# A change to a kernel

A Trainium2 kernel in raw Bass for eight cores. Each change is traced through the code before it is run; then its result is given, and at the end why.

## The inputs

From the reference program:

~~~python
kernel_name = 'mk_audio_tower_d1_tok_audfeat1024_r4_edd173'
~~~

The reference program's inputs, by name, type and shape, before any split over the cores:

~~~text
x: float32 [128, 250, 256]
L0_tok_w: float32 [256, 256]
L0_attn_time_maa_x: float32 [256]
L0_attn_time_maa_wkvrg: float32 [5, 256]
L0_attn_tm_w1: float32 [256, 160]
L0_attn_tm_w2: float32 [5, 32, 256]
L0_attn_time_decay: float32 [256]
L0_attn_td_w1: float32 [256, 64]
L0_attn_td_w2: float32 [64, 256]
L0_attn_time_faaaa: float32 [16, 16]
L0_attn_Wr: float32 [256, 256]
L0_attn_Wk: float32 [256, 256]
L0_attn_Wv: float32 [256, 256]
L0_attn_Wg: float32 [256, 256]
L0_attn_Wo: float32 [256, 256]
L0_attn_ln_w: float32 [256]
L0_attn_ln_b: float32 [256]
L0_ffn_combine_weights: float32 [2048, 8]
L0_ffn_top_idx: int32 [512, 8]
L0_ffn_W1: float32 [8, 256, 1024]
L0_ffn_b1: float32 [8, 1024]
L0_ffn_W2: float32 [8, 1024, 256]
L0_ffn_b2: float32 [8, 256]
~~~

## The kernel

This version passes the check below. Parts that the changes do not touch are left out, as marked.

~~~python
from contextlib import ExitStack
import concourse.bass as bass
from concourse import mybir
F32 = mybir.dt.float32
I32 = mybir.dt.int32
BF16 = mybir.dt.bfloat16
ALU = mybir.AluOpType
ACT = mybir.ActivationFunctionType
AX_X = mybir.AxisListType.X
P = 128
C = 256
NC = C // P
T = 125
B = 128
NCORES = 8
BL = B // NCORES
EPS = 1e-5
SIZES = (4, 4, 4, 4)
NG = len(SIZES)
assert sum(SIZES) == BL
STARTS = tuple(sum(SIZES[:g]) * T for g in range(NG))
GB = max(SIZES)
GT = GB * T
K = 16
HEADS = P // K
LORA = 32
NMIX = 5
DW = 64
UNITS = NC * K
BATCH = 4
BATCHES = UNITS // BATCH
QUAD = 32
VREP_RING, RING, RS_RING = 6, 4, 10
PADS, MADE = 3, 6
E, CAP, FF, NTOK = 8, 512, 1024, 2048
NF = FF // P
TPE = CAP // P
HALVES = 2
NH = NF // HALVES
W_RING = 2 * HALVES
EARLY = 5
MOE = "moe"
MSEQ = -(-NTOK // T)
MFULL = MSEQ // NCORES
MT = MFULL * T + NTOK - (MSEQ - 1) * T
MTILES = -(-MT // P)
PLACES = 104
PASSES = -(-MT // PLACES)
assert PLACES <= P
assert MSEQ == NCORES * MFULL + 1 and MT <= STARTS[NG - 2]
COL = {"maa_x": 0, "maa": NC, "decay": NC * 6, "u": NC * 7, "ln_w": NC * 8, "ln_b": NC * 9}
NPAR = NC * 10
AHEAD_SLOT = {"tok0": 0, "tok1": 1, "mean": 4, "var": 7}
AHEAD_STEP = {"gate": 3, "cent": 5, "xn": 9, "sx": 10, "xxx": 11}
DIFF_STEP = 26
FRONT_SLOT = {"m": 12, "m4": 13, "td": 20, "ww0": 23, "ww1": 23, "v0": 18, "v1": 19, "k0": 21, "k1": 22, "r0": 24, "r1": 25,
              **{f"delta{f}{c}": (17, 16, 15, 20, 23)[f] for f in range(NMIX) for c in range(NC)}}
ADD_TURN = {2: 1, 1: 2, 3: 3, 4: 4}
MIX_PART = {2: 0, 1: 1, 0: 2, 3: 0, 4: 1}
MIX_AFTER = {3: "v1", 4: "k1"}
LOAD_STEP = 10
GATE_SLOT = {"g0": 1, "g1": 2}
RUK_SLOT = {"ruk0": 3, "ruk1": 8}
TABLE_SLOTS = {**{(n, u): name for n in range(NG) for u, name in ((7, "exp"), (12, "tanh"), (22, "exp"), (31, "tanh"))},
               (NG - 1, 4): "gelu", (NG - 1, 8): "exp", (NG - 1, 12): "gelu", (NG - 1, 28): "gelu",
               (NG, 4): "gelu", (NG, 9): "exp", (NG, 11): "gelu", (NG, 27): "exp", (NG, 29): "gelu", (NG + 1, 8): "exp"}
SCAN_SLOT = {"var0": 27}
TAIL_SLOT = {"var1": 9, "out0": 18, "out1": 20}
TAKE_0, TAKE_1 = 23, 7
YLAG = 5
FRONT_BANKS, TAIL_BANKS = 4, 1
NORM_WALK = 2
NORM_SLOT = {"mean": 22, "var": 25, "turn0": 28, "turn1": 29, "turn2": 30}
EXPERT_AT = [(n * UNITS + u) for n, u in ((NG - 1, 4), (NG - 1, 13), (NG - 1, 19), (NG, 4), (NG, 11), (NG, 16), (NG, 21), (NG, 26))]
PICK_LAG, GATHER_LAG, HALF_LAG, OUT_LAG = -4, -2, 2, 4
LISTS_SLOT, SPREAD_SLOT = 4, 0
SCATTER_SLOT = {6: (0, 1), 10: (2, 3, 4), 14: (5, 6, 7)}
LAST_WALK = NG + 1
def walks():
    def at(g):
        return g if 0 <= g < NG else None
    return [(at(s + 1), at(s + 1), at(s), at(s - 1)) for s in range(-1, NG + 1)]
def due(n, u, lag):
    return [e for e in range(E) if EXPERT_AT[e] + lag == n * UNITS + u]
def pe_uses(kind):
    uses = []
    for n, (ahead, front, scan, tail) in enumerate(walks()):
        stages = {"front": [(front, FRONT_SLOT), (ahead, AHEAD_SLOT), (scan, GATE_SLOT)],
                  "tail": [(tail, TAIL_SLOT), (scan, RUK_SLOT), (scan, SCAN_SLOT)]}[kind]
        uses += ((n, slot, order, use, g) for order, (g, slots) in enumerate(stages) if g is not None
                       for use, slot in slots.items())
        if kind == "front" and n == NORM_WALK:
            uses += [(n, slot, 3, use, MOE) for use, slot in NORM_SLOT.items()]
    if kind == "front":
        for e in range(PASSES * E):
            for order, (use, lag) in enumerate((("gather", GATHER_LAG), ("h0_", 0), ("h1_", HALF_LAG), ("o", OUT_LAG))):
                if e < E:
                    uses.append((*divmod(EXPERT_AT[e] + lag, UNITS), 4 + order, f"{use}{e}", MOE))
                else:
                    uses.append((len(walks()), e, 4 + order, f"{use}{e}", MOE))
    uses.sort()
    return [(n, slot, use, g) for n, slot, _, use, g in uses]
FRONT_TURN = {(use, g): n for n, (_, _, use, g) in enumerate(pe_uses("front"))}
TAIL_TURN = {(use, g): n for n, (_, _, use, g) in enumerate(pe_uses("tail"))}
def value_of(u):
    return u % BATCH * (K // BATCH) + u % K // BATCH
def lora_rows(f):
    first = f * LORA if f < NMIX - 1 else (f - 1) * LORA
    return slice(first, first + LORA)
def wait(eng, sem, value):
    if value > 0:
        eng.wait_ge(sem, value)
def tower(nc, d):
    with ExitStack() as ctx:
        def sb(name, shape, dt=F32):
            return ctx.enter_context(nc.sbuf_tensor(name, shape, dt))
        def ps(name):
            return ctx.enter_context(nc.psum_tensor(name, [P, 512], F32))
        def sem(name):
            return ctx.enter_context(nc.semaphore(name))
        w_tok, w_r, w_k, w_v, w_g, w_o = (sb(n, [P, NC, C]) for n in ("w_tok", "w_r", "w_k", "w_v", "w_g", "w_o"))
        tm_w1 = sb("tm_w1", [P, NC, NMIX * LORA])
        tm_w2 = sb("tm_w2", [P, NMIX, C])
        td_w1 = sb("td_w1", [P, NC, P])
        td_w2 = sb("td_w2", [P, C])
        head_u = sb("head_u", [P, NC, P])
        head_mean = sb("head_mean", [P, P])
        head_to_value = sb("head_to_value", [P, P])
        value_sum = sb("value_sum", [P, K // BATCH, QUAD])
        w_v_sum = sb("w_v_sum", [P, NC * NC, HEADS])
        mean_w = sb("mean_w", [P, P])
        eps4 = sb("eps4", [P, 1])
        eps1 = sb("eps1", [P, 1])
        ahead_buf = sb("ahead_buf", [P, 4 * NC * GT])
        def ahead_part(first, chunks):
            return ahead_buf[:, first * GT:(first + chunks) * GT].rearrange("p (c n) -> p c n", n=GT)
        x_in = ahead_part(0, 2 * NC)
        diff, h2 = x_in[:, 0:NC], x_in[:, NC:2 * NC]
        th = cent = ahead_part(2 * NC, NC)
        sq_xxx = ahead_part(3 * NC, NC)
        h_res = sb("h_res", [P, 3, NC, GT])
        rstd = sb("rstd", [P, GT])
        xn = sb("xn", [P, NC, GB, T + 1])
        sx = sb("sx", [P, NC, GT])
        m_buf = sb("m_buf", [P, 3 * GT])
        m_a, m_b, td_h = (m_buf[:, n * GT:(n + 1) * GT] for n in range(3))
        mixed = sb("mixed", [P, 3, NC, GT])
        rk = m_buf[:, 0:NC * GT].rearrange("p (c n) -> p c n", n=GT)
        w_s = sb("w_s", [P, NC, GB, T])
        k_s = sb("k_s", [P, NC, GT])
        r_s = sb("r_s", [P, 2, NC, GB, T])
        v_f = sb("v_f", [P, NC, GT])
        gate = sb("gate", [P, 2, NC, GT])
        y_now = sb("y_now", [P, NC, GT])
        vrep = sb("vrep", [P, VREP_RING, GT])
        kv = sb("kv", [P, GT])
        state = sb("state", [P, RING, GT + 1])
        rs = sb("rs", [P, RS_RING, GT])
        y = sb("y", [P, NC, GT])
        y_sq = sb("y_sq", [P, NC, GT])
        params = sb("params", [P, NPAR])
        ident = sb("ident", [P, P])
        slots = sb("slots", [P, P])
        slot_col = sb("slot_col", [P, 1])
        b1 = sb("b1", [P, E, NF])
        b2 = sb("b2", [E, C])
        h_moe = sb("h_moe", [P, NC, MT])
        idx = sb("idx", [P, E * TPE], I32)
        idx_f = sb("idx_f", [P, E * TPE])
        row_of = sb("row_of", [P, E, E], BF16)
        pos8 = sb("pos8", [E, MT])
        scale8 = sb("scale8", [E, MT])
        pos_t = sb("pos_t", [P, MTILES, E])
        most8 = sb("most8", [E, 1])
        most = sb("most", [1, 1])
        overflow = sb("overflow", [1, 1], I32)
        x_rows = sb("x_rows", [P, MTILES, C])
        weights = sb("weights", [P, W_RING, 2 * NC * FF // HALVES])
        hid = sb("hid", [P, NF, PLACES])
        x_got = sb("x_got", [P, 2, NC * PLACES])
        pick = sb("pick", [P, 2, MTILES, PLACES])
        o_rows = sb("o_rows", [P, E, C])
        flat_weights = weights[:].rearrange("p s n -> p (s n)")
        same = flat_weights[:, 0:E * TPE * MT // 2].bitcast(BF16).rearrange("p (t n) -> p t n", n=MT)
        flat_gate = gate[:].rearrange("p a c n -> p (a c n)")
        ids = flat_gate[:, 0:MT]
        own_w, present, places, ones8 = (flat_gate[0:E, (n + 1) * MT:(n + 2) * MT] for n in range(4))
        moe_cent, moe_sq, moe_xn = (weights[:, W_RING - 1, n * NC * MT:(n + 1) * NC * MT]
                                    .rearrange("p (c n) -> p c n", n=MT) for n in range(3))
        W_PART = NC * FF // HALVES
        w1 = weights[:, :, 0:W_PART].rearrange("p s (c f) -> p s c f", c=NC)
        w2 = weights[:, :, W_PART:2 * W_PART].rearrange("p s (n c) -> p s n c", c=C)
        flat_xn, flat_sx = xn[:].rearrange("p c b t -> p (c b t)"), sx[:].rearrange("p c n -> p (c n)")
        wide = [(ahead_buf, n * 2 * MT) for n in range(E - 2)] + [(flat_xn, 0), (flat_sx, 0)]
        scale_wide = [part[:, at:at + MT] for part, at in wide]
        pos_wide = [part[:, at + MT:at + 2 * MT] for part, at in wide]
        spread = mixed[:].rearrange("p f c n -> p (f c n)")[:, 0:E * MT].rearrange("p (e n) -> p e n", n=MT)
        front_bank = [ps(f"front{n}") for n in range(FRONT_BANKS)]
        tail_bank = [ps(f"tail{n}") for n in range(TAIL_BANKS)]
        y_ps = ps("y_ps")
        w_ps = ps("w_ps")
        k_ps = ps("k_ps")
        sum_banks = (w_ps, k_ps)
        params_ready = sem("params_ready")
        lists_ready = sem("lists_ready")
        biases_ready = sem("biases_ready")
        picks_made = sem("picks_made")
        same_ready = sem("same_ready")
        counted = sem("counted")
        count_step = sem("count_step")
        pos_ready = sem("pos_ready")
        turned = sem("turned")
        turned_read = sem("turned_read")
        flag_ready = sem("flag_ready")
        moe_squared = sem("moe_squared")
        moe_rstd_ready = sem("moe_rstd_ready")
        moe_xn_ready = sem("moe_xn_ready")
        w_loaded = [sem(f"w_loaded{n}") for n in range(W_RING)]
        pick_ready = sem("pick_ready")
        rows_zeroed = sem("rows_zeroed")
        lists_wide = [sem(f"lists_wide{n}") for n in range(E)]
        spread_made = sem("spread_made")
        outputs_padded = sem("outputs_padded")
        scattered = sem("scattered")
        places_moved = sem("places_moved")
        moe_summed = sem("moe_summed")
        moe_stored = sem("moe_stored")
        tok_ready = sem("tok_ready")
        small_ready = sem("small_ready")
        big_ready = sem("big_ready")
        zeroed = sem("zeroed")
        made = sem("made")
        w_v_summed = sem("w_v_summed")
        w_v_ready = sem("w_v_ready")
        front_filled = [sem(f"front_filled{n}") for n in range(FRONT_BANKS)]
        front_read = [sem(f"front_read{n}") for n in range(FRONT_BANKS)]
        tail_filled = [sem(f"tail_filled{n}") for n in range(TAIL_BANKS)]
        tail_read = [sem(f"tail_read{n}") for n in range(TAIL_BANKS)]
        x_loaded = sem("x_loaded")
        diff_ready = sem("diff_ready")
        gated = sem("gated")
        h_ready = sem("h_ready")
        res_ready = sem("res_ready")
        squared = sem("squared")
        rstd_ready = sem("rstd_ready")
        xn_ready = sem("xn_ready")
        sx_ready = sem("sx_ready")
# ... lines 248 to 269 left out
        def place(use, g):
            if (use, g) in FRONT_TURN:
                turn, n = divmod(FRONT_TURN[use, g], FRONT_BANKS)
                return front_bank[n], turn, front_filled[n], front_read[n]
            turn, n = divmod(TAIL_TURN[use, g], TAIL_BANKS)
            return tail_bank[n], turn, tail_filled[n], tail_read[n]
        def bank_of(use, g):
            return place(use, g)[0]
        def read_sem(use, g):
            return place(use, g)[3]
        def free(eng, use, g):
            _, turn, _, read = place(use, g)
            wait(eng, read, turn)
        def filled(eng, use, g):
            _, turn, fill, _ = place(use, g)
            wait(eng, fill, turn + 1)
        def was_read(eng, use, g):
            _, turn, _, read = place(use, g)
            wait(eng, read, turn + 1)
        def cols(g):
            return MT if g == MOE else SIZES[g] * T
        def by_seq(ap):
            return ap.rearrange("p (b t) -> p b t", t=T)
        def moe_cols(g):
            return min(max(MT - STARTS[g], 0), cols(g))
        def stores(count):
            return sum(moe_cols(g) < cols(g) for g in range(max(count, 0)))
        def rows_of(j):
            return min(P, MT - j * P)
        def load_unit(eng, unit):
            e, half = divmod(unit, HALVES)
            for part in range(2):
                eng.dma_start(weights[:, unit % W_RING, part * W_PART:(part + 1) * W_PART],
                              d["W"][e % E, half, :, part * W_PART:(part + 1) * W_PART]) \
                    .then_inc(w_loaded[unit % W_RING], 16)
        def load_lists(eng, e):
            for to, source in ((scale_wide, scale8), (pos_wide, pos8)):
                eng.dma_start(to[e % E], source[e % E:e % E + 1, :].unsqueeze(1).to_broadcast([1, P, MT])) \
                    .then_inc(lists_wide[e % E], 16)
        def if_overflow(engine):
            engine.wait_ge(flag_ready, 1)
            return engine.If(engine.value_load(overflow[0:1, 0:1], min_val=0, max_val=1) > 0)
        block = ctx.enter_context(nc.Block())
        def each_slot(eng_slot):
            for n, stages in enumerate(walks()):
                for u in range(UNITS):
                    eng_slot(n, u, *stages)
        def load_x(eng, g):
            eng.dma_start(x_in[:, :, 0:cols(g)], x_dram[:, :, STARTS[g]:STARTS[g] + cols(g)]).then_inc(x_loaded, 16)
        def load_square(eng, tile, name, done):
            eng.dma_start(tile[:], d[name].rearrange("(c p) n -> p c n", p=P)).then_inc(done, 16)
        SMALL = 1 + NMIX + 2 + 4
        def x_f(f):
            return mixed[:, MIX_PART[f]]
        def make_diff(engine, g):
            engine.tensor_tensor(diff[:, :, 0:cols(g)], x_in[:, 0:NC, 0:cols(g)], x_in[:, NC:2 * NC, 0:cols(g)],
                                 ALU.subtract).then_inc(diff_ready, 1)
        def make_sx(engine, g):
            for c in range(NC):
                last = engine.tensor_tensor(by_seq(sx[:, c, 0:cols(g)]), xn[:, c, 0:SIZES[g], 0:T],
                                            xn[:, c, 0:SIZES[g], 1:T + 1], ALU.subtract)
            last.then_inc(sx_ready, 1)
# ... lines 332 to 350 left out
            def spread_values(u, g):
                c, v = u // K, value_of(u)
                if u % K == 0:
                    sp.wait_ge(v_stored[g % 2][c], 16 * (g // 2 + 1))
                wait(sp, kv_ready, g * UNITS + u - VREP_RING + 1)
                rows = d["v_rows"][g % 2, c, v * HEADS:(v + 1) * HEADS, 0:cols(g)]
                at = (g * UNITS + u) % VREP_RING
                sp.dma_start(vrep[:, at, 0:cols(g)], rows.unsqueeze(0).to_broadcast([K, HEADS, cols(g)])) \
                    .then_inc(vrep_loaded[at], 16)
# ... lines 360 to 381 left out
        def _(pe):
            pe.wait_ge(made, MADE)
            pe.wait_ge(tok_ready, 16)
            def dense(use, g, weights, moving):
                bank, _, fill, _ = place(use, g)
                free(pe, use, g)
                for i in range(NC):
                    last = nc.tensor.matmul(bank[:, 0:cols(g)], weights(i), moving(i)[:, 0:cols(g)],
                                            start=(i == 0), stop=(i == NC - 1))
                last.then_inc(fill, 1)
            def single(use, g, weights, moving):
                bank, _, fill, _ = place(use, g)
                free(pe, use, g)
                nc.tensor.matmul(bank[:, 0:cols(g)], weights, moving[:, 0:cols(g)], start=True, stop=True) \
                    .then_inc(fill, 1)
            def choose_rows():
                pe.wait_ge(picks_made, E + 1)
                for t in range(E * TPE):
                    if t % TPE == 0:
                        pe.wait_ge(same_ready, t // TPE + 1)
                    last = nc.tensor.matmul(y_ps[0:E, 0:MT], row_of[:, t // TPE, :], same[:, t, :],
                                            start=(t == 0), stop=(t == E * TPE - 1))
                last.then_inc(counted, 1)
            def turn_places():
                pe.wait_ge(pos_ready, 1)
                for j in range(MTILES):
                    rows = slice(j * P, j * P + rows_of(j))
                    nc.tensor.transpose(y_ps[0:rows_of(j), j * E:(j + 1) * E], pos8[:, rows], ident[0:E, 0:E])
                at = MTILES * E
                nc.tensor.transpose(y_ps[0:1, at:at + E], most8[:], ident[0:E, 0:E]).then_inc(turned, 1)
# ... lines 412 to 414 left out
                    for group in range(NG):
                        if moe_cols(group):
                            was_read(pe, "out0", group)
                            was_read(pe, "out1", group)
                    dense(use, g, lambda i: mean_w[:], lambda i: h_moe[:, i, :])
                elif use == "var":
                    pe.wait_ge(moe_squared, 1)
                    dense(use, g, lambda i: mean_w[:], lambda i: moe_sq[:, i, :])
                else:
                    j = int(use[-1])
                    pe.wait_ge(moe_xn_ready, 1)
                    free(pe, use, g)
                    for i in range(NC):
                        last = nc.tensor.transpose(bank[0:rows_of(j), i * P:(i + 1) * P],
                                                   moe_xn[:, i, j * P:j * P + rows_of(j)], ident[:])
                    last.then_inc(fill, 1)
            def gather(e):
                pe.wait_ge(pick_ready, e + 1)
                if e == 0:
                    for j in range(MTILES):
                        was_read(pe, f"turn{j}", MOE)
                bank, _, fill, _ = place(f"gather{e}", MOE)
                free(pe, f"gather{e}", MOE)
                for i in range(NC):
                    for j in range(MTILES):
                        last = nc.tensor.matmul(bank[:, i * PLACES:(i + 1) * PLACES], x_rows[:, j, i * P:(i + 1) * P],
                                                pick[:, e % 2, j, :], start=(j == 0), stop=(j == MTILES - 1))
                last.then_inc(fill, 1)
            def first_layer(e, half):
                unit, use = e * HALVES + half, f"h{half}_{e}"
                pe.wait_ge(w_loaded[unit % W_RING], 32 * (unit // W_RING + 1))
                was_read(pe, f"gather{e}", MOE)
                bank, _, fill, _ = place(use, MOE)
                free(pe, use, MOE)
                for n in range(NH):
                    for i in range(NC):
                        last = nc.tensor.matmul(bank[:, n * PLACES:(n + 1) * PLACES],
                                                w1[:, unit % W_RING, i, n * P:(n + 1) * P],
                                                x_got[:, e % 2, i * PLACES:(i + 1) * PLACES],
                                                start=(i == 0), stop=(i == NC - 1))
                last.then_inc(fill, 1)
            def second_layer(e):
                bank, _, fill, _ = place(f"o{e}", MOE)
                free(pe, f"o{e}", MOE)
                for n in range(NF):
                    if n % NH == 0:
                        was_read(pe, f"h{n // NH}_{e}", MOE)
                    unit = e * HALVES + n // NH
                    last = nc.tensor.matmul(bank[0:PLACES, 0:C], hid[:, n, :], w2[:, unit % W_RING, n % NH, :],
                                            start=(n == 0), stop=(n == NF - 1))
                last.then_inc(fill, 1)
            def scatter(e):
                if e == 0:
                    pe.wait_ge(biases_ready, 16 * 4)
                    pe.wait_ge(scanned, NG * UNITS)
                    for c in range(NC):
                        nc.tensor.matmul(sum_banks[c][:, 0:MT], b2[:, c * P:(c + 1) * P], scale8[:], start=True,
                                         stop=False, skip_group_check=True)
                was_read(pe, f"o{e}", MOE)
                pe.wait_ge(spread_made, e + 1)
                for c in range(NC):
                    last = nc.tensor.matmul(sum_banks[c][:, 0:MT], o_rows[:, e % E, c * P:(c + 1) * P],
                                            spread[:, e % E], start=False, stop=True, skip_group_check=True)
                last.then_inc(scattered, 1)
            def moe_use(use):
                if use in NORM_SLOT:
                    norm_use(use, MOE)
                elif use.startswith("gather"):
                    gather(int(use[6:]))
                elif use.startswith("h"):
                    first_layer(int(use[3:]), int(use[1]))
                else:
                    second_layer(int(use[1:]))
            def front_use(use, g):
                chunk = int(use[-1]) if use[-1].isdigit() else 0
                out = slice(chunk * P, (chunk + 1) * P)
                if use in ("tok0", "tok1"):
                    wait(pe, diff_ready, g + 1)
                    dense(use, g, lambda i: w_tok[:, i, out], lambda i: diff[:, i, :])
                elif use == "mean":
                    wait(pe, h_ready, g + 1)
                    dense(use, g, lambda i: mean_w[:], lambda i: h2[:, i, :])
                elif use == "var":
                    wait(pe, squared, g + 1)
                    dense(use, g, lambda i: mean_w[:], lambda i: sq_xxx[:, i, :])
                elif use in ("m", "m4"):
                    if g == 0 and use == "m":
                        pe.wait_ge(small_ready, 16 * SMALL)
                    wait(pe, xxx_ready, (g + 1) * NC)
                    first = 0 if use == "m" else LORA
                    dense(use, g, lambda i: tm_w1[:, i, first:first + P], lambda i: sq_xxx[:, i, :])
                elif use.startswith("delta"):
                    f = int(use[-2])
                    was_read(pe, "m" if f < NMIX - 1 else "m4", g)
                    single(use, g, tm_w2[:, f, out], m_a if f < NMIX - 1 else m_b)
                elif use == "td":
                    wait(pe, xw_ready, g + 1)
                    dense(use, g, lambda i: td_w1[:, i, :], lambda i: x_f(0)[:, i, :])
                elif use in ("ww0", "ww1"):
                    was_read(pe, "td", g)
                    single(use, g, td_w2[:, out], td_h)
                else:
                    f, weight = {"k": (1, w_k), "v": (2, w_v), "r": (3, w_r), "g": (4, w_g)}[use[0]]
                    wait(pe, xf_ready, g * (NMIX - 1) + ADD_TURN[f])
                    if g == 0:
                        pe.wait_ge(big_ready, 16 * 4)
                        if use[0] == "v":
                            pe.wait_ge(w_v_ready, 1)
                    dense(use, g, lambda i: weight[:, i, out], lambda i: x_f(f)[:, i, :])
            def tail_use(use, g):
                c = int(use[-1])
                if use in ("ruk0", "ruk1"):
                    was_read(pe, f"r{c}", g)
                    single(use, g, head_u[:, c, :], rk[:, c, :])
                elif use in ("var0", "var1"):
                    wait(pe, y_squared, g * NC + c + 1)
                    single(use, g, head_mean[:], y_sq[:, c, :])
                else:
                    wait(pe, z_ready, g * NC + NC)
                    dense(use, g, lambda i: w_o[:, i, c * P:(c + 1) * P], lambda i: y[:, i, :])
            def sum_keys(b, g):
                c, j = divmod(b, K // BATCH)
                wait(pe, rs_ready, g * UNITS + (b + 1) * BATCH)
                if j == 0:
                    wait(pe, y_read, g * NC + c)
                for q in range(BATCH):
                    u = b * BATCH + q
                    last = nc.tensor.matmul(y_ps[q * QUAD:(q + 1) * QUAD, 0:cols(g)], value_sum[:, j, :],
                                            rs[:, (g * UNITS + u) % RS_RING, 0:cols(g)], start=(j == 0),
                                            stop=(j == K // BATCH - 1))
                last.then_inc(y_part, 1)
            uses = [(n, slot, use, g, kind, f) for kind, f in (("front", front_use), ("tail", tail_use))
                    for n, slot, use, g in pe_uses(kind)]
            def slot(n, u, ahead, front, scan, tail):
                if n == 0 and u == AHEAD_SLOT["var"] + 1:
                    choose_rows()
                if n == 0 and u == FRONT_SLOT["m4"] + 1:
                    turn_places()
                b, off = divmod(u - YLAG, BATCH)
                if off == BATCH - 1:
                    if b >= 0 and scan is not None:
                        sum_keys(b, scan)
                    if b < 0 and tail is not None:
                        sum_keys(BATCHES + b, tail)
                for walk, at, use, g, kind, emit in uses:
                    if (walk, at) == (n, u):
                        if g == MOE:
                            moe_use(use)
                        else:
                            emit(use, g)
                if n == LAST_WALK:
                    for e in SCATTER_SLOT.get(u, ()):
                        scatter(e)
            each_slot(slot)
            with if_overflow(nc.tensor):
                for e in range(E, PASSES * E):
                    gather(e)
                    for half in range(HALVES):
                        first_layer(e, half)
                    second_layer(e)
                    scatter(e)
        @block.vector
        def _(dve):
            nc.vector.memset(tm_w2[:], 0.0).then_inc(zeroed, 1)
            nc.vector.memset(td_w1[:], 0.0).then_inc(zeroed, 1)
            nc.vector.memset(td_w2[:], 0.0).then_inc(zeroed, 1)
            nc.vector.memset(mean_w[:], 1.0 / C).then_inc(made, 1)
            nc.vector.memset(eps4[:], 4 * EPS).then_inc(made, 1)
            nc.vector.memset(eps1[:], EPS).then_inc(made, 1)
            nc.vector.memset(w_s[:, :, :, 0:1], 0.0)
            nc.vector.memset(r_s[:, :, :, :, 0:1], 0.0).then_inc(made, 1)
            nc.vector.memset(state[:, :, 0:1], 0.0).then_inc(made, 1)
            nc.vector.memset(xn[:, :, :, 0:1], 0.0).then_inc(made, 1)
            def set_up():
                dve.wait_ge(small_ready, 16 * SMALL)
                dve.wait_ge(params_ready, 16)
                for c in range(NC):
                    u_col = params[:, COL["u"] + c:COL["u"] + c + 1]
                    nc.vector.tensor_scalar(head_u[:, c, :], head_to_value[:], u_col, None, ALU.mult)
                nc.vector.tensor_scalar(head_mean[:], head_mean[:], 1.0 / K, None, ALU.mult)
                by_head = w_v[:].rearrange("p i (o v h) -> p (i o) h v", o=NC, h=HEADS)
                nc.vector.tensor_reduce(w_v_sum[:], by_head, AX_X, ALU.add).then_inc(w_v_summed, 1)
                dve.wait_ge(w_v_summed, 1)
                for n in range(NC * NC):
                    total = w_v_sum[:, n].unsqueeze(2).to_broadcast([P, HEADS, K])
                    last = nc.vector.scalar_tensor_tensor(by_head[:, n], total, -1.0 / K, by_head[:, n], ALU.mult,
                                                          ALU.add)
                last.then_inc(w_v_ready, 1)
            def compare_lists(first, last_expert):
                if first == 0:
                    dve.wait_ge(lists_ready, 16 * 4)
                    nc.vector.tensor_copy(idx_f[:], idx[:]).then_inc(count_step, 1)
                    dve.wait_ge(count_step, 1)
                for t in range(first * TPE, last_expert * TPE):
                    last = nc.vector.tensor_scalar(same[:, t, :], ids, idx_f[:, t:t + 1], None, ALU.is_equal)
                    if t % TPE == TPE - 1:
                        last.then_inc(same_ready, 1)
            def place_rows():
                dve.wait_ge(counted, 1)
                count = y_ps[0:E, 0:MT]
                nc.vector.memset(o_rows[P - QUAD:, :, :], 0.0).then_inc(outputs_padded, 1)
                nc.vector.memset(ones8, 1.0).then_inc(count_step, 1)
                nc.vector.tensor_tensor(scale8[:], count, own_w, ALU.mult).then_inc(count_step, 1)
                nc.vector.tensor_scalar(present, count, 1.0, None, ALU.min).then_inc(count_step, 1)
                dve.wait_ge(count_step, 4)
                nc.vector.tensor_tensor_scan(places, ones8, present, 0.0, ALU.mult, ALU.add).then_inc(count_step, 1)
                dve.wait_ge(count_step, 5)
                nc.vector.tensor_tensor(places, places, present, ALU.mult).then_inc(count_step, 1)
                dve.wait_ge(count_step, 6)
                nc.vector.tensor_reduce(most8[:], places, AX_X, ALU.max)
                nc.vector.tensor_scalar(pos8[:], places, -1.0, None, ALU.add).then_inc(pos_ready, 1)
            def take_places():
                nc.vector.memset(pos_t[:], -1.0).then_inc(turned_read, 1)
                dve.wait_ge(turned, 1)
                dve.wait_ge(turned_read, 1)
                for j in range(MTILES):
                    rows = rows_of(j)
                    nc.vector.tensor_copy(pos_t[0:rows, j, :], y_ps[0:rows, j * E:(j + 1) * E])
                at = MTILES * E
                nc.vector.tensor_reduce(most[:], y_ps[0:1, at:at + E], AX_X, ALU.max).then_inc(turned_read, 1)
                dve.wait_ge(turned_read, 2)
                nc.vector.tensor_scalar(overflow[:], most[:], float(PLACES), None, ALU.is_gt).then_inc(flag_ready, 1)
            def make_pick(e):
                if e >= 2:
                    filled(dve, f"gather{e - 2}", MOE)
                nc.vector.tensor_tensor(pick[:, e % 2], slots[:, 0:PLACES].unsqueeze(1).to_broadcast([P, MTILES, PLACES]),
                                        pos_t[:, :, e % E:e % E + 1].to_broadcast([P, MTILES, PLACES]),
                                        ALU.is_equal).then_inc(pick_ready, 1)
            def make_spread(e):
                dve.wait_ge(lists_wide[e % E], 32 * (e // E + 1))
                wait(dve, scattered, e - E + 1)
                nc.vector.scalar_tensor_tensor(spread[:, e % E], pos_wide[e % E], slot_col[:],
                                               scale_wide[e % E], ALU.is_equal, ALU.mult) \
                    .then_inc(spread_made, 1)
            def multiply(u, g):
                c = u // K
                if u == 0:
                    was_read(dve, "k0", g)
                    was_read(dve, "k1", g)
                count = g * UNITS + u
                wait(dve, vrep_loaded[count % VREP_RING], 16 * (count // VREP_RING + 1))
                wait(dve, scanned, count)
                if u % K == 0:
                    keys = k_s[:, c, 0:cols(g)]
                else:
                    wait(dve, k_placed, g * NC + c + 1)
                    keys = k_ps[:, 0:cols(g)]
                nc.vector.tensor_tensor(kv[:, 0:cols(g)], vrep[:, count % VREP_RING, 0:cols(g)], keys, ALU.mult) \
                    .then_inc(kv_ready, 1)
            def scan_unit(u, g):
                if u == 0:
                    wait(dve, decay_ready, g * NC + NC)
                wait(dve, kv_ready, g * UNITS + u + 1)
                wait(dve, rs_ready, g * UNITS + u + 1 - RING)
                if u % K == 0:
                    w = w_s[:, u // K, 0:SIZES[g]].rearrange("p b t -> p (b t)")
                else:
                    wait(dve, w_placed, g * NC + u // K + 1)
                    w = w_ps[:, 0:cols(g)]
                nc.vector.tensor_tensor_scan(state[:, u % RING, 1:cols(g) + 1], w,
                                             kv[:, 0:cols(g)],
                                             0.0, ALU.mult, ALU.add).then_inc(scanned, 1)
            def take_y(c, g):
                wait(dve, y_part, g * BATCHES + (c + 1) * (K // BATCH))
                if g > 0:
                    filled(dve, "out1", g - 1)
                nc.vector.tensor_tensor(y[:, c, 0:cols(g)], y_ps[:, 0:cols(g)], y_now[:, c, 0:cols(g)],
                                        ALU.add).then_inc(y_read, 1)
            def slot(n, u, ahead, front, scan, tail):
                if n == 0 and u == 0:
                    dve.wait_ge(x_loaded, 16)
                    make_diff(nc.vector, 0)
                    compare_lists(0, EARLY)
                if n == 0 and u == AHEAD_STEP["cent"] + 1:
                    compare_lists(EARLY, E)
                if n == 0 and u == FRONT_SLOT["m"]:
                    set_up()
                    place_rows()
                if n == 0 and u == FRONT_SLOT["m4"] + 1:
                    take_places()
                if n == NORM_WALK and u == NORM_SLOT["mean"] + 1:
                    filled(dve, "mean", MOE)
                    dve.wait_ge(counted, 1)
                    mean = bank_of("mean", MOE)[:, 0:MT].unsqueeze(1).to_broadcast([P, NC, MT])
                    nc.vector.tensor_tensor(moe_cent, h_moe[:], mean, ALU.subtract).then_inc(read_sem("mean", MOE), 1)
                if n == NORM_WALK and u == NORM_SLOT["var"] + 2:
                    dve.wait_ge(moe_rstd_ready, 1)
                    for i in range(NC):
                        last = nc.vector.tensor_tensor(moe_xn[:, i, :], moe_cent[:, i, :], rstd[:, 0:MT], ALU.mult)
                    last.then_inc(moe_xn_ready, 1)
                if n == 1 and u == 2:
                    dve.wait_ge(biases_ready, 16 * 4)
                for e in due(n, u, PICK_LAG):
                    make_pick(e)
                if n == LAST_WALK and u == SPREAD_SLOT:
                    for e in range(E):
                        make_spread(e)
                if scan is not None:
                    multiply(u, scan)
                    scan_unit(u, scan)
                if scan is not None:
                    for c in range(NC):
                        if u == RUK_SLOT[f"ruk{c}"] + 1:
                            use = f"ruk{c}"
                            filled(dve, use, scan)
                            was_read(dve, f"v{c}", scan)
                            wait(dve, y_read, (scan - 1) * NC + c + 1)
                            nc.vector.tensor_tensor(y_now[:, c, 0:cols(scan)], bank_of(use, scan)[:, 0:cols(scan)],
                                                    v_f[:, c, 0:cols(scan)], ALU.mult) \
                                .then_inc(read_sem(use, scan), 1)
                    if u == TAKE_0:
                        take_y(0, scan)
                if tail is not None:
                    g = tail
                    if u == TAKE_1:
                        take_y(1, g)
                    for c in range(NC):
                        use = f"out{c}"
                        if u == TAIL_SLOT[use] + 1:
                            filled(dve, use, g)
                            wait(dve, res_ready, g + 1)
                            first = moe_cols(g)
                            if first:
                                last = nc.vector.tensor_tensor(
                                    h_moe[:, c, STARTS[g]:STARTS[g] + first], bank_of(use, g)[:, 0:first],
                                    h_res[:, g % 3, c, 0:first], ALU.add)
                            if first < cols(g):
                                last = nc.vector.tensor_tensor(
                                    h_res[:, g % 3, c, first:cols(g)], bank_of(use, g)[:, first:cols(g)],
                                    h_res[:, g % 3, c, first:cols(g)], ALU.add)
                            last.then_inc(read_sem(use, g), 1)
                if front is not None:
                    g = front
                    for f in range(NMIX):
                        if u == FRONT_SLOT[f"delta{f}0"] + 1:
                            for c in range(NC):
                                use = f"delta{f}{c}"
                                maa = params[:, COL["maa"] + f * NC + c:COL["maa"] + f * NC + c + 1]
                                filled(dve, use, g)
                                if f in MIX_AFTER:
                                    filled(dve, MIX_AFTER[f], g)
                                nc.vector.scalar_tensor_tensor(x_f(f)[:, c, 0:cols(g)], bank_of(use, g)[:, 0:cols(g)],
                                                               maa, sx[:, c, 0:cols(g)], ALU.add, ALU.mult) \
                                    .then_inc(read_sem(use, g), 1)
                    for c in range(NC):
                        if u == FRONT_SLOT[f"r{c}"] + 1:
                            use = f"r{c}"
                            wait(dve, r_copied, g * NC + c + 1)
                            was_read(dve, "k1", g)
                            nc.vector.tensor_tensor(rk[:, c, 0:cols(g)], bank_of(use, g)[:, 0:cols(g)],
                                                    k_s[:, c, 0:cols(g)], ALU.mult) \
                                .then_inc(read_sem(use, g), 1)
                if ahead is not None:
                    g = ahead
                    if u == AHEAD_STEP["gate"]:
                        was_read(dve, "tok0", g)
                        was_read(dve, "tok1", g)
                        nc.vector.scalar_tensor_tensor(th[:, :, 0:cols(g)], th[:, :, 0:cols(g)], 1.0,
                                                       diff[:, :, 0:cols(g)], ALU.add, ALU.mult).then_inc(gated, 1)
                        wait(dve, gated, g + 1)
                        nc.vector.scalar_tensor_tensor(h2[:, :, 0:cols(g)], x_in[:, NC:2 * NC, 0:cols(g)], 2.0,
                                                       th[:, :, 0:cols(g)], ALU.mult, ALU.add).then_inc(h_ready, 1)
                    if u == AHEAD_STEP["cent"]:
                        filled(dve, "mean", g)
                        mean = bank_of("mean", g)[:, 0:cols(g)].unsqueeze(1).to_broadcast([P, NC, cols(g)])
                        nc.vector.tensor_tensor(cent[:, :, 0:cols(g)], h2[:, :, 0:cols(g)], mean, ALU.subtract) \
                            .then_inc(read_sem("mean", g), 1)
                    if u == AHEAD_STEP["xn"]:
                        wait(dve, rstd_ready, g + 1)
                        wait(dve, xf_ready, g * (NMIX - 1))
                        for c in range(NC):
                            last = nc.vector.tensor_tensor(xn[:, c, 0:SIZES[g], 1:T + 1], by_seq(cent[:, c, 0:cols(g)]),
                                                           by_seq(rstd[:, 0:cols(g)]), ALU.mult)
                        last.then_inc(xn_ready, 1)
                    if u == AHEAD_STEP["sx"] and g == 0:
                        dve.wait_ge(xn_ready, 1)
                        make_sx(nc.vector, g)
                    if u == AHEAD_STEP["xxx"]:
                        if g == 0:
                            dve.wait_ge(params_ready, 16)
                        wait(dve, sx_ready, g + 1)
                        for c in range(NC):
                            maa_x = params[:, COL["maa_x"] + c:COL["maa_x"] + c + 1]
                            nc.vector.scalar_tensor_tensor(by_seq(sq_xxx[:, c, 0:cols(g)]), by_seq(sx[:, c, 0:cols(g)]),
                                                           maa_x, xn[:, c, 0:SIZES[g], 1:T + 1], ALU.mult, ALU.add) \
                                .then_inc(xxx_ready, 1)
            each_slot(slot)
            with if_overflow(nc.vector):
                for e in range(E, PASSES * E):
                    if e % E == 0:
                        filled(dve, f"gather{e - 1}", MOE)
                        nc.vector.tensor_scalar(pos_t[:], pos_t[:], float(PLACES), None, ALU.subtract) \
                            .then_inc(places_moved, 1)
                        nc.vector.tensor_scalar(slot_col[:], slot_col[:], float(PLACES), None, ALU.add) \
                            .then_inc(places_moved, 1)
                        dve.wait_ge(places_moved, 2 * (e // E))
                    make_pick(e)
                    make_spread(e)
                dve.wait_ge(scattered, PASSES * E)
            dve.wait_ge(scattered, E)
            for c in range(NC):
# ... lines 816 to 825 left out
            def read_state(u, g):
                wait(pool, scanned, g * UNITS + u + 1)
                if u == 0:
                    wait(pool, r_copied, g * NC + NC)
                wait(pool, y_part, (g * UNITS + u - RS_RING) // BATCH + 1)
                r = r_s[:, g % 2, u // K, 0:SIZES[g]].rearrange("p b t -> p (b t)")
                nc.gpsimd.tensor_tensor(rs[:, (g * UNITS + u) % RS_RING, 0:cols(g)], r,
                                        state[:, u % RING, 0:cols(g)], ALU.mult) \
                    .then_inc(rs_ready, 1)
            def normalise(c, g):
                wait(pool, yrstd_ready, g * NC + c + 1)
                nc.gpsimd.tensor_tensor(y[:, c, 0:cols(g)], y[:, c, 0:cols(g)], y_sq[:, c, 0:cols(g)],
                                        ALU.mult).then_inc(yn_ready, 1)
            def apply_gate(c, g):
                wait(pool, affine_ready, g * NC + c + 1)
                was_read(pool, f"g{c}", g)
                nc.gpsimd.tensor_tensor(y[:, c, 0:cols(g)], y[:, c, 0:cols(g)],
                                        gate[:, g % 2, c, 0:cols(g)], ALU.mult).then_inc(z_ready, 1)
# ... lines 844 to 877 left out
        def _(act):
            def tanh_tables():
                nc.scalar.preload_act_table_set("silu_and_others")
# ... lines 881 to 885 left out
            act.dma_start(head_to_value[:], d["head_to_value"]).then_inc(small_ready, 16)
            act.dma_start(value_sum[:], d["value_sum"].rearrange("p (j m) -> p j m", m=QUAD)).then_inc(small_ready, 16)
            load_square(act, w_g, "Wg", big_ready)
            load_square(act, w_o, "Wo", big_ready)
            TABLES = {"tanh": "silu_and_others", "exp": "natural_log_exp_and_others", "gelu": "gelu_apprx_tanh_and_others"}
            act.wait_ge(made, MADE)
            def column(name, c):
                return params[:, COL[name] + c:COL[name] + c + 1]
            def inverse_root(out, use, g, eps, done):
                filled(act, use, g)
                nc.scalar.activation(out, bank_of(use, g)[:, 0:cols(g)], ACT.Ln, bias=eps[:]).then_inc(read_sem(use, g), 1)
                was_read(act, use, g)
                nc.scalar.activation(out, out, ACT.Exp, scale=-0.5).then_inc(done, 1)
            def place_keys(c, g):
                was_read(act, f"k{c}", g)
                wait(act, kv_ready, g * UNITS + c * K)
                nc.scalar.copy(k_ps[:, 0:cols(g)], k_s[:, c, 0:cols(g)]).then_inc(k_placed, 1)
            def place_decays(c, g):
                wait(act, decay_ready, g * NC + c + 1)
                wait(act, scanned, g * UNITS + c * K)
                nc.scalar.copy(w_ps[:, 0:cols(g)], w_s[:, c, 0:SIZES[g]].rearrange("p b t -> p (b t)")) \
                    .then_inc(w_placed, 1)
            def square(c, g):
                wait(act, y_read, g * NC + c + 1)
                wait(act, yn_ready, (g - 1) * NC + c + 1)
                nc.scalar.activation(y_sq[:, c, 0:cols(g)], y[:, c, 0:cols(g)], ACT.Square).then_inc(y_squared, 1)
            def take_rows(e):
                use = f"gather{e}"
                filled(act, use, MOE)
                if e >= 2:
                    filled(act, f"h{HALVES - 1}_{e - 2}", MOE)
                nc.scalar.copy(x_got[:, e % 2, :], bank_of(use, MOE)[:, 0:NC * PLACES]).then_inc(read_sem(use, MOE), 1)
            def gelu(e, half):
                use = f"h{half}_{e}"
                filled(act, use, MOE)
                if e > 0:
                    filled(act, f"o{e - 1}", MOE)
                for n in range(half * NH, (half + 1) * NH):
                    at = n % NH * PLACES
                    last = nc.scalar.activation(hid[:, n, :], bank_of(use, MOE)[:, at:at + PLACES], ACT.Gelu_apprx_tanh,
                                                bias=b1[:, e % E, n:n + 1])
                last.then_inc(read_sem(use, MOE), 1)
            def take_outputs(e):
                filled(act, f"o{e}", MOE)
                act.wait_ge(outputs_padded, 1)
                wait(act, scattered, e - E + 1)
                nc.scalar.copy(o_rows[0:PLACES, e % E, :], bank_of(f"o{e}", MOE)[0:PLACES, 0:C]) \
                    .then_inc(read_sem(f"o{e}", MOE), 1)
            def slot(n, u, ahead, front, scan, tail):
# ... lines 935 to 1080 left out
def core_sequences():
    rest = list(range(MSEQ, B))
    cores = []
    for j in range(NCORES):
        own = list(range(j * MFULL, (j + 1) * MFULL)) + ([MSEQ - 1] if j == 0 else [])
        cores.append(own + [rest.pop(0) for _ in range(BL - len(own))])
    return cores
def kernel(**inputs):
# ... lines 1089 to 1091 left out
    def get(name):
        return np.asarray(inputs[name])
    def columns(a):
        return a.reshape(-1, P).T
# ... lines 1096 to 1101 left out
    shared = {
# ... lines 1103 to 1111 left out
        "head_to_value": (own[:, None] % HEADS == own % HEADS).astype(np.float32),
        "value_sum": (np.arange(QUAD) == np.arange(K // BATCH)[:, None] * HEADS + (own % HEADS)[:, None, None])
        .astype(np.float32).reshape(P, -1),
        "idx": idx.reshape(TPE, P, E).transpose(1, 2, 0).reshape(P, E * TPE),
# ... lines 1116 to 1140 left out
    d = {name[3:]: nc.dram_tensor(name, a.shape, mybir.dt.from_np(a.dtype), kind="ExternalInput").ap()
         for name, a in in_maps[0].items()}
    d["v_rows"] = nc.dram_tensor("v_rows", (2, NC, P, GT), F32, kind="Internal").ap()
    d["out"] = nc.dram_tensor("out", (C, BL * T), F32, kind="ExternalOutput").ap()
# ... lines 1145 to 1151 left out
~~~

## The check

Each version is built for the chip and then run in the instruction-level simulator with its race detector on. The run must end, and the outputs must be finite and agree with the reference within bounds. A version can fail by a data race, a semaphore race, a deadlock, NaN or inf, wrong values, a read of memory that it has not written, or a refusal by the build. The simulator fills memory that was never written with NaN and refuses most reads of bytes that still belong to an earlier tile.

## Change 1, to the kernel above

~~~diff
--- before.py
+++ after.py
@@ -44,7 +44,7 @@
 MFULL = MSEQ // NCORES
 MT = MFULL * T + NTOK - (MSEQ - 1) * T
 MTILES = -(-MT // P)
-PLACES = 104
+PLACES = 48
 PASSES = -(-MT // PLACES)
 assert PLACES <= P
 assert MSEQ == NCORES * MFULL + 1 and MT <= STARTS[NG - 2]
@@ -612,7 +612,7 @@
             def place_rows():
                 dve.wait_ge(counted, 1)
                 count = y_ps[0:E, 0:MT]
-                nc.vector.memset(o_rows[P - QUAD:, :, :], 0.0).then_inc(outputs_padded, 1)
+                nc.vector.memset(o_rows[:, :, :], 0.0).then_inc(outputs_padded, 1)
                 nc.vector.memset(ones8, 1.0).then_inc(count_step, 1)
                 nc.vector.tensor_tensor(scale8[:], count, own_w, ALU.mult).then_inc(count_step, 1)
                 nc.vector.tensor_scalar(present, count, 1.0, None, ALU.min).then_inc(count_step, 1)
~~~

### Trace

1. The hunks, in order.
   - `PLACES = 104` becomes 48. It sizes `hid`, `x_got`, `pick`, the gather, hidden and output slices of the front banks, `PASSES`, the overflow threshold and the steps of `pos_t` and `slot_col`.
   - The memset of `o_rows` goes from partitions 96..127 to all 128; `outputs_padded` is still raised once.

2. Constants. `MSEQ`=17, `MFULL`=2, `MT`=250+48=298, `MTILES`=3. `PASSES`=ceil(298/48)=7, formerly 3. The asserts hold: 48<=128, and 298<=`STARTS[2]`=1000. All resized tiles shrink. Seven passes cover 336 places, enough for 298.

3. Is the overflow branch taken? An even spread puts at most 512*298/2048, about 74 rows, of each expert on a core. That exceeds 48 and stays below 104. The flag is `most > PLACES`, so the branch probably runs where formerly it was probably skipped. The drawn indices are not printed, but every rank must be right either way.

4. Does a rank above 47 go wrong in pass 0? `spread` compares `pos_wide` with `slot_col` on 128 partitions, so rank 60 matches partition 60, assuming `slot_col` starts at the partition number. `take_outputs` writes `o_rows[0:PLACES]`, partitions 0..47. Rows 48..127 are what the widened memset zeroes, so the product is 0. In pass 1 `slot_col` starts at 48 and rank 60 matches partition 12, where its output lies. In pass 6 the base is 288, still exact in fp32. Each rank counts once, and `b2` is added only at `e == 0`.

5. Can the wide memset erase outputs? `act.wait_ge(outputs_padded, 1)` precedes every copy into `o_rows`, and PE reads it after `was_read(pe, f"o{e}", MOE)`. No printed writer comes earlier. Start partition 0 is legal, and VectorE may write SBUF. This closes.

6. Pick side. `pos_t` falls by 48 per pass; absent rows start at -1 and go to -49, never matching 0..47. Rank 60 becomes 12 in pass 1. An empty pass gathers zeros; its hidden values are finite and its spread columns zero.

7. PSUM shapes. Gather output is 2*48=96 columns, hidden 4*48=192, the second layer `bank[0:48, 0:256]`; each fits 512 columns. Every group opens with start and finishes before the next opens in that bank, so bits set on partitions 48..63 do no harm. `scatter` accumulates on all 128 partitions of the sum banks, which `b2` opened.

8. Turns. `pe_uses` places e=8..55 after all walks, sorted by e then gather, h0, h1, o. The branch loop on PE emits the same order. `w_loaded` for unit 111 waits 32*28=896. `scattered` ends at 56, matching `PASSES * E`. `lists_wide` waits 32*7=224 at e=55.

9. Ring reuse. `make_pick(55)` waits for gather 53, and `make_spread(55)` waits `scattered` 48. `take_outputs(55)` waits 48 too. These close. The overflow loop of ACT is left out, so its reload guards are not judged.

10. Vector order at a pass boundary, e=16. `filled(dve, "gather15")` shows pick 15 was made and finished, so changing `pos_t` is ordered after its reader. Is `slot_col` equally covered? `make_spread(15)` reads it and raises `spread_made` to 16. PE runs gather 15 after scatter 14, which proves only `spread_made` 15. So no semaphore orders the read of spread 15 before the add on `slot_col`.

11. Testing that gap: both instructions sit on the Vector queue, with the `pos_t` subtraction between them. The Trainium skill calls that queue strict FIFO. Its warning concerns a read after a write, while this is a write after a read. The new value is then awaited by `dve.wait_ge(places_moved, 2 * (e // E))`. Values are likely safe; a strict detector might still report the pair. At e=8 the gap is covered: scatter 7 waits `spread_made` 8, precedes `out0` on PE, and VectorE waits for `out0`.

12. Flag. `overflow` is written with `flag_ready` raised by the same instruction, and `if_overflow` waits for it before the load. The decision is one per core and shared by its engines.

13. Weighing. The values follow through seven passes and the padding hunk matches the smaller `PLACES`. The riskiest new access is the matmul reading `o_rows` partitions 48..95, closed by `memset(o_rows[:, :, :], 0.0)` with the `outputs_padded` wait. The remaining doubt is the `slot_col` write at e=16, followed by the unseen overflow loop. A pass is forecast, with a data race as the main alternative.

Verdict before the run: it passes the check (chance of passing: 66 in 100).

### Result

The version passed the check.

## Why change 1 passed

A near version read memory that it had not written, or went out of bounds:

~~~text
RuntimeError: Attempt to read data for sbuf tensor o_rows (id: 64) accessed memory that's partially uninitialized
~~~

From that version to this one:

~~~diff
--- before.py
+++ after.py
@@ -613,5 +613,5 @@
                 dve.wait_ge(counted, 1)
                 count = y_ps[0:E, 0:MT]
-                nc.vector.memset(o_rows[P - QUAD:, :, :], 0.0).then_inc(outputs_padded, 1)
+                nc.vector.memset(o_rows[:, :, :], 0.0).then_inc(outputs_padded, 1)
                 nc.vector.memset(ones8, 1.0).then_inc(count_step, 1)
                 nc.vector.tensor_tensor(scale8[:], count, own_w, ALU.mult).then_inc(count_step, 1)
~~~

The dangerous place is the second operand of `scatter`. It reads `o_rows[:, e % E, c * P:(c + 1) * P]` on all 128 partitions, while `take_outputs` writes only `o_rows[0:PLACES, e % E, :]`, now partitions 0..47.

The old memset started at `P - QUAD` = 96. That met the copies when `PLACES` was 104, since 0..103 and 96..127 overlap. With 48 it leaves 48..95 with no writer. The near version differs only in that line, and its run stopped on `o_rows` as "partially uninitialized", which fits those 48 partitions.

`memset(o_rows[:, :, :], 0.0)` closes the gap. `act.wait_ge(outputs_padded, 1)` keeps it ahead of every copy, and PE reads after `was_read(pe, f"o{e}", MOE)`.

Zero is also the right value: `spread` can match a rank on partitions 48..127, which pass 0 must not add. The later passes move `pos_t` and `slot_col` by 48, and seven passes cover 336 places against `MT` = 298. Whether the overflow branch ran is not shown.

The deciding rule, that every byte of `o_rows` that a matmul reads must have been written, comes from the message; the extents come from the code.

On a chip. No chip run of this version is shown, and a pass in the simulator leaves that open.

The trace in hindsight. The forecast was right. Steps 4 and 5 decided it: copies fill partitions 0..47, the wide memset supplies 48..127, and `outputs_padded` orders it before the copies. The recount agrees: 7 passes, 56 scatters, 896 for unit 111 on `w_loaded`, 96 and 192 columns, and scatter 7 at slot 14 ahead of `out0` at slot 18.

Step 3's claim that the branch probably runs was a guess from an average of at most about 74 rows, since the indices are not printed. Step 9 left the unseen overflow loop of ACT open. The pass shows no reported fault in what was executed. It does not settle the `slot_col` pair at e=16 of steps 10 and 11; nothing printed shows that the branch ran.

To carry over. When a constant that bounds a partial write shrinks, add up the partitions written by the copy and by the padding memset, and compare them with the full range the matmul reads.
